# Layer-0 expert weights: the closing sum of each token group moved out of the weight stream into its own counted stream

A Trainium2 kernel in Tile, reviewed for correctness before it was run.

## The reference

~~~python
import numpy as np
import jax
import jax.numpy as jnp
def _softmax(x, axis=-1):
    return jax.nn.softmax(x, axis=axis)
def _gelu(x):
    return jax.nn.gelu(x, approximate=True)
def _silu(x):
    return jax.nn.silu(x)
def _sigmoid(x):
    return jax.nn.sigmoid(x)
def _layernorm(x, axis=-1, eps=1e-05):
    m = jnp.mean(x, axis=axis, keepdims=True)
    v = jnp.var(x, axis=axis, keepdims=True)
    return (x - m) / jnp.sqrt(v + eps)
def _scatter_add(tgt, idx, src, axis=0):
    return tgt.at[idx].add(src)
def _segment_sum(src, seg, n):
    return jax.ops.segment_sum(src, seg, n)
kernel_name = 'mk_seq_preln_d2_jaxref_r8_3889a9'
def setup_inputs(seed: int=0):
    np.random.seed(seed)
    _w = jnp.asarray
    def _L0_attn_setup():
        import jax, jax.numpy as jnp
        import numpy as np
        import math
        D_MODEL = 256
        NUM_HEAD = 16
        HEAD_DIM = D_MODEL // NUM_HEAD
        def _trunc_normal(key, shape, std):
            return jax.random.truncated_normal(key, -3.0, 3.0, shape, dtype=jnp.float32) * std
        key = jax.random.key(seed)
        kx, kp, ko = jax.random.split(key, 3)
        b, s = (4, 256)
        x = jax.random.normal(kx, (b, s, D_MODEL), dtype=jnp.float32)
        sigma_p = math.sqrt(2.0 / (D_MODEL + 3 * D_MODEL))
        w_project = _trunc_normal(kp, (3 * D_MODEL, D_MODEL), sigma_p)
        sigma_o = math.sqrt(2.0 / (D_MODEL + D_MODEL))
        w_out = _trunc_normal(ko, (D_MODEL, D_MODEL), sigma_o)
        return {'x': x, 'w_project': w_project, 'w_out': w_out}
    _L0_attn_in = _L0_attn_setup()
    def _L0_ffn_setup():
        import jax, jax.numpy as jnp
        import numpy as np
        TOP_K = 2
        key = jax.random.key(seed)
        k1, k2, k3, k4, k5 = jax.random.split(key, 5)
        B, S, H, O, E = (2, 128, 256, 256, 8)
        hidden_states = jax.random.normal(k1, (B, S, H), dtype=jnp.float32)
        router_w = jax.random.normal(k2, (O * E, H), dtype=jnp.float32) * 0.02
        router_b = jnp.zeros((O * E,), dtype=jnp.float32)
        expert_w = jax.random.normal(k3, (E, O, H), dtype=jnp.float32) * 0.02
        expert_b = jnp.zeros((E, O), dtype=jnp.float32)
        return {'hidden_states': hidden_states, 'router_w': router_w, 'router_b': router_b, 'expert_w': expert_w, 'expert_b': expert_b}
    _L0_ffn_in = _L0_ffn_setup()
    def _L1_attn_setup():
        import jax, jax.numpy as jnp
        import numpy as np
        NUM_HEADS = 16
        NUM_KV_HEADS = 4
        HEAD_DIM = 128
        HIDDEN = 256
        SEQ = 256
        BATCH = 2
        Q_PER_GROUP = NUM_HEADS // NUM_KV_HEADS
        GROUP_SIZE = (Q_PER_GROUP + 2) * HEAD_DIM
        TOTAL_PROJ = NUM_KV_HEADS * GROUP_SIZE
        key = jax.random.key(seed)
        k1, k2, k3 = jax.random.split(key, 3)
        x = jax.random.normal(k1, (SEQ, BATCH, HIDDEN), dtype=jnp.float32)
        w_qkv = jax.random.normal(k2, (TOTAL_PROJ, HIDDEN), dtype=jnp.float32) * 0.02
        w_proj = jax.random.normal(k3, (HIDDEN, NUM_HEADS * HEAD_DIM), dtype=jnp.float32) * 0.02
        return {'x': x, 'w_qkv': w_qkv, 'w_proj': w_proj}
    _L1_attn_in = _L1_attn_setup()
    def _L1_ffn_setup():
        import jax, jax.numpy as jnp
        import numpy as np
        BLOCK_SIZE = 32
        HIDDEN_SIZE = 256
        MLP_DIM = 2048
        NVFP4_LUT = jnp.array([0.0, 0.5, 1.0, 1.5, 2.0, 3.0, 4.0, 6.0, 0.0, -0.5, -1.0, -1.5, -2.0, -3.0, -4.0, -6.0], dtype=jnp.float32)
        def dequant_nvfp4(W_packed, scales, block=BLOCK_SIZE):
            N = W_packed.shape[0]
            low = W_packed & 15
            high = W_packed >> 4 & 15
            idx = jnp.stack([low, high], axis=-1).reshape(N, -1)
            vals = NVFP4_LUT[idx]
            K = vals.shape[1]
            vals = vals.reshape(N, K // block, block) * scales[:, :, None]
            return vals.reshape(N, K)
        key = jax.random.key(seed)
        ks = jax.random.split(key, 7)
        x = jax.random.normal(ks[0], (4, 32, HIDDEN_SIZE), dtype=jnp.float32)
        gate_W_packed = jax.random.randint(ks[1], (MLP_DIM, HIDDEN_SIZE // 2), 0, 32, dtype=jnp.int32)
        gate_scales = jax.random.uniform(ks[2], (MLP_DIM, HIDDEN_SIZE // BLOCK_SIZE), dtype=jnp.float32) * 0.1 + 0.001
        up_W_packed = jax.random.randint(ks[3], (MLP_DIM, HIDDEN_SIZE // 2), 0, 32, dtype=jnp.int32)
        up_scales = jax.random.uniform(ks[4], (MLP_DIM, HIDDEN_SIZE // BLOCK_SIZE), dtype=jnp.float32) * 0.1 + 0.001
        down_W_packed = jax.random.randint(ks[5], (HIDDEN_SIZE, MLP_DIM // 2), 0, 32, dtype=jnp.int32)
        down_scales = jax.random.uniform(ks[6], (HIDDEN_SIZE, MLP_DIM // BLOCK_SIZE), dtype=jnp.float32) * 0.1 + 0.001
        return {'x': x, 'gate_W_packed': gate_W_packed, 'gate_scales': gate_scales, 'up_W_packed': up_W_packed, 'up_scales': up_scales, 'down_W_packed': down_W_packed, 'down_scales': down_scales}
    _L1_ffn_in = _L1_ffn_setup()
    _d = {'L0_attn_x': _L0_attn_in['x'], 'L0_attn_w_project': _L0_attn_in['w_project'], 'L0_attn_w_out': _L0_attn_in['w_out'], 'L0_ffn_router_w': _L0_ffn_in['router_w'], 'L0_ffn_router_b': _L0_ffn_in['router_b'], 'L0_ffn_expert_w': _L0_ffn_in['expert_w'], 'L0_ffn_expert_b': _L0_ffn_in['expert_b'], 'L1_attn_w_qkv': _L1_attn_in['w_qkv'], 'L1_attn_w_proj': _L1_attn_in['w_proj'], 'L1_ffn_gate_W_packed': _L1_ffn_in['gate_W_packed'], 'L1_ffn_gate_scales': _L1_ffn_in['gate_scales'], 'L1_ffn_up_W_packed': _L1_ffn_in['up_W_packed'], 'L1_ffn_up_scales': _L1_ffn_in['up_scales'], 'L1_ffn_down_W_packed': _L1_ffn_in['down_W_packed'], 'L1_ffn_down_scales': _L1_ffn_in['down_scales']}
    _x0 = _d['L0_attn_x']
    _d['L0_attn_x'] = jax.random.normal(jax.random.fold_in(jax.random.key(seed), 1), (4, 512, 256), dtype=_x0.dtype)
    del _x0
    return _d
def reference(L0_attn_x, L0_attn_w_project, L0_attn_w_out, L0_ffn_router_w, L0_ffn_router_b, L0_ffn_expert_w, L0_ffn_expert_b, L1_attn_w_qkv, L1_attn_w_proj, L1_ffn_gate_W_packed, L1_ffn_gate_scales, L1_ffn_up_W_packed, L1_ffn_up_scales, L1_ffn_down_W_packed, L1_ffn_down_scales):
    def _L0_attn_ref(x, w_project, w_out):
        import jax, jax.numpy as jnp
        import numpy as np
        import math
        D_MODEL = 256
        NUM_HEAD = 16
        HEAD_DIM = D_MODEL // NUM_HEAD
        def _trunc_normal(key, shape, std):
            return jax.random.truncated_normal(key, -3.0, 3.0, shape, dtype=jnp.float32) * std
        b, s, d = x.shape
        qkv = jnp.einsum('bsd,od->bso', x, w_project)
        qkv = qkv.reshape(b, s, 3, NUM_HEAD, HEAD_DIM)
        qkv = jnp.transpose(qkv, (2, 0, 3, 1, 4))
        q, k, v = (qkv[0], qkv[1], qkv[2])
        att = jnp.einsum('bhqd,bhkd->bhqk', q, k) / math.sqrt(HEAD_DIM)
        causal = jnp.triu(jnp.ones((s, s), dtype=bool), k=1)
        att = jnp.where(causal[None, None, :, :], jnp.float32(-1000000000.0), att)
        att = jax.nn.softmax(att, axis=-1)
        out = jnp.einsum('bhqk,bhkd->bhqd', att, v)
        out = jnp.transpose(out, (0, 2, 1, 3)).reshape(b, s, d)
        return jnp.einsum('bsd,od->bso', out, w_out)
    def _L0_ffn_ref(hidden_states, router_w, router_b, expert_w, expert_b):
        import jax, jax.numpy as jnp
        import numpy as np
        TOP_K = 2
        B, S, H = hidden_states.shape
        E, O, _ = expert_w.shape
        T = B * S
        h = hidden_states.reshape(T, H)
        logits = (h @ router_w.T + router_b).reshape(T, O, E)
        probs = jax.nn.softmax(logits.astype(jnp.float32), axis=-1)
        w, sel = jax.lax.top_k(probs, TOP_K)
        w = w / jnp.sum(w, axis=-1, keepdims=True)
        w = w.astype(h.dtype)
        t_idx = jnp.arange(T)[:, None, None]
        c = jnp.zeros((T, E), dtype=h.dtype).at[t_idx, sel].add(w)
        expert_out = jnp.einsum('th,eoh->teo', h, expert_w) + expert_b[None, :, :]
        final = jnp.einsum('te,teo->to', c, expert_out)
        return final.reshape(B, S, O)
    def _L1_attn_ref(x, w_qkv, w_proj):
        import jax, jax.numpy as jnp
        import numpy as np
        NUM_HEADS = 16
        NUM_KV_HEADS = 4
        HEAD_DIM = 128
        HIDDEN = 256
        SEQ = 256
        BATCH = 2
        Q_PER_GROUP = NUM_HEADS // NUM_KV_HEADS
        GROUP_SIZE = (Q_PER_GROUP + 2) * HEAD_DIM
        TOTAL_PROJ = NUM_KV_HEADS * GROUP_SIZE
        s, b, _ = x.shape
        qkv = jnp.einsum('sbh,ph->sbp', x, w_qkv)
        qkv = qkv.reshape(s, b, NUM_KV_HEADS, GROUP_SIZE)
        q = qkv[..., :Q_PER_GROUP * HEAD_DIM].reshape(s, b, NUM_HEADS, HEAD_DIM)
        k = qkv[..., Q_PER_GROUP * HEAD_DIM:(Q_PER_GROUP + 1) * HEAD_DIM]
        v = qkv[..., (Q_PER_GROUP + 1) * HEAD_DIM:]
        q = q.transpose(1, 2, 0, 3)
        k = jnp.repeat(k.transpose(1, 2, 0, 3), Q_PER_GROUP, axis=1)
        v = jnp.repeat(v.transpose(1, 2, 0, 3), Q_PER_GROUP, axis=1)
        scale = 1.0 / jnp.sqrt(jnp.asarray(HEAD_DIM, dtype=x.dtype))
        scores = jnp.einsum('bhsd,bhtd->bhst', q, k) * scale
        attn = jax.nn.softmax(scores, axis=-1)
        out = jnp.einsum('bhst,bhtd->bhsd', attn, v)
        out = out.transpose(2, 0, 1, 3).reshape(s, b, NUM_HEADS * HEAD_DIM)
        return jnp.einsum('sbe,he->sbh', out, w_proj)
    def _L1_ffn_ref(x, gate_W_packed, gate_scales, up_W_packed, up_scales, down_W_packed, down_scales):
        import jax, jax.numpy as jnp
        import numpy as np
        BLOCK_SIZE = 32
        HIDDEN_SIZE = 256
        MLP_DIM = 2048
        NVFP4_LUT = jnp.array([0.0, 0.5, 1.0, 1.5, 2.0, 3.0, 4.0, 6.0, 0.0, -0.5, -1.0, -1.5, -2.0, -3.0, -4.0, -6.0], dtype=jnp.float32)
        def dequant_nvfp4(W_packed, scales, block=BLOCK_SIZE):
            N = W_packed.shape[0]
            low = W_packed & 15
            high = W_packed >> 4 & 15
            idx = jnp.stack([low, high], axis=-1).reshape(N, -1)
            vals = NVFP4_LUT[idx]
            K = vals.shape[1]
            vals = vals.reshape(N, K // block, block) * scales[:, :, None]
            return vals.reshape(N, K)
        B, S, H = x.shape
        xt = x.reshape(B * S, H)
        Wg = dequant_nvfp4(gate_W_packed, gate_scales)
        Wu = dequant_nvfp4(up_W_packed, up_scales)
        Wd = dequant_nvfp4(down_W_packed, down_scales)
        gate = jnp.einsum('th,nh->tn', xt, Wg)
        up = jnp.einsum('th,nh->tn', xt, Wu)
        gelu = jnp.tanh(0.7978845608028654 * (gate + 0.044715 * gate ** 3)) * gate * 0.5 + gate * 0.5
        inter = gelu * up
        out = jnp.einsum('tn,hn->th', inter, Wd)
        return out.reshape(B, S, H)
    x = L0_attn_x
    x = x + _L0_attn_ref(_layernorm(x, axis=-1), L0_attn_w_project, L0_attn_w_out)
    x = x + _L0_ffn_ref(_layernorm(x, axis=-1), L0_ffn_router_w, L0_ffn_router_b, L0_ffn_expert_w, L0_ffn_expert_b)
    x = x + _L1_attn_ref(_layernorm(x, axis=-1), L1_attn_w_qkv, L1_attn_w_proj)
    x = x + _L1_ffn_ref(_layernorm(x, axis=-1), L1_ffn_gate_W_packed, L1_ffn_gate_scales, L1_ffn_up_W_packed, L1_ffn_up_scales, L1_ffn_down_W_packed, L1_ffn_down_scales)
    return x
_drawn_inputs = setup_inputs
def setup_inputs(seed=0):
    import zlib
    import numpy as np
    out = dict(_drawn_inputs(seed))
    spreads = {'L0_ffn_router_b': (0.0, 0.1), 'L0_ffn_expert_b': (0.0, 0.1)}
    factors = {'L1_attn_w_qkv': 8.0, 'L1_attn_w_proj': 8.0}
    for name, (base, spread) in spreads.items():
        noise = np.random.default_rng([zlib.crc32(name.encode()), seed]).standard_normal(out[name].shape)
        drawn = base * np.exp(spread * noise) if base else spread * noise
        out[name] = jnp.asarray(drawn.astype(out[name].dtype))
    for name, factor in factors.items():
        out[name] = (out[name] * factor).astype(out[name].dtype)
    return out
~~~

## The kernel before

This version passed the check below.

Parts that the change does not touch are left out, as marked.

~~~python
from contextlib import ExitStack
import concourse.bass as bass
import concourse.tile as tile
from concourse import mybir
from concourse._compat import with_exitstack
from concourse.masks import make_identity
F32 = mybir.dt.float32
BF16 = mybir.dt.bfloat16
I32 = mybir.dt.int32
AF = mybir.ActivationFunctionType
ALU = mybir.AluOpType
AX = mybir.AxisListType
PSUM = bass.MemoryType.PSUM
P = 128
HID = 256
NS, NB = 4, 512
NT = 16
NC = 4
NBLK = 4
EPS = 1e-5
NEG = -1.0e30
NH0 = 16
NE = 8
NKV, HPK = 4, 4
SCALE1 = 1.0 / (128.0**0.5)
NJ = 8
# ... lines 27 to 45 left out
):
    nc = tc.nc
    const = ctx.enter_context(tc.tile_pool(name="const", bufs=1))
    xres = const.tile([P, NT, HID], F32, name="xres")
# ... lines 50 to 61 left out
    ident = const.tile([P, P], F32, name="ident")
    make_identity(nc, ident)
    minus_half = const.tile([P, 4], F32, name="minus_half")
    nc.vector.memset(minus_half, -0.5)
    half_t = const.tile([P, 1], F32, name="half_t")
    nc.vector.memset(half_t, 0.5)
    minus_12 = const.tile([P, 1], F32, name="minus_12")
    nc.vector.memset(minus_12, -12.0)
    last_16 = const.tile([P, 1], F32, name="last_16")
    nc.vector.tensor_scalar(last_16, ident[:, P - 1 : P], 16.0, None, ALU.mult)
    mask32 = const.tile([P, 32], F32, name="mask32")
# ... lines 73 to 75 left out
    fold8 = const.tile([P, 8], F32, name="fold8")
# ... lines 77 to 79 left out
    mask8 = const.tile([P, NS, 8], F32, name="mask8")
    nc.vector.tensor_copy(mask8, fold8.unsqueeze(1).to_broadcast([P, NS, 8]))
    dn = ctx.enter_context(ExitStack())
    ps_dn = dn.enter_context(tc.tile_pool(name="dn", bufs=2, space=PSUM))
    w_ffn0 = ctx.enter_context(ExitStack())
    wa = w_ffn0.enter_context(tc.tile_pool(name="w_ffn0", bufs=1, side="right"))
    rw = wa.tile([P, 2, NE, HID], F32, name="rw")
    ew = wa.tile([P, 2, NE, HID], F32, name="ew")
    b1 = w_ffn0.enter_context(tc.tile_pool(name="f0_1", bufs=1, side="right"))
    b2 = w_ffn0.enter_context(tc.tile_pool(name="f0_2", bufs=2, side="right"))
    b5 = w_ffn0.enter_context(tc.tile_pool(name="f0_5", bufs=8, side="right"))
    slot = 0
    def need(engine, cost, gap=0, cond=None):
        return engine, cost, gap, cond
    class Stream:
# ... lines 95 to 107 left out
    streams = []
    deferred = []
    def defer(emit, slots=1, last=False):
        deferred.append((slot + slots, emit, last))
    def emit_deferred(last):
        for due in [d for d in deferred if d[0] <= slot and d[2] == last]:
            deferred.remove(due)
            due[1]()
    left = {"PE": 0.0, "DVE": 0.0}
    def fill(**budget):
# ... lines 118 to 123 left out
        while again:
            again = False
            for stream in list(streams):
                while stream.ready(left):
                    engine, cost = stream.go()
                    left[engine] -= cost
                    again = True
                if stream.next is None:
                    streams.remove(stream)
        emit_deferred(True)
    normed = []
    def norm_pieces(j, pool, small, out, deinterleave=False, cond=None):
        yield need("DVE", 1.0, cond=lambda: not normed and (cond is None or cond()))
        normed.append(j)
        st = small.tile([P, 4, 6], F32, tag="ln_st", name=f"ln_st{j}")
        mv = small.tile([P, 4, 2], F32, tag="ln_mv", name=f"ln_mv{j}")
        rs = small.tile([P, 4], F32, tag="ln_rs", name=f"ln_rs{j}")
# ... lines 141 to 146 left out
        v = small.tile([P, 4], F32, tag="rs_v", name=f"rs_v{j}")
        nc.vector.tensor_scalar(v, mv[:, :, 1], EPS, None, ALU.add)
        nc.gpsimd.tensor_tensor(rs, v, minus_half, ALU.pow)
        xn = pool.tile([P, 4, HID], F32, tag="xn", name=f"xn{j}")
        for t in range(4):
            if t % 2 == 0:
                yield need("DVE", 0.9, not t)
            src, dst = xres[:, 4 * j + t, :], xn[:, t, :]
            if deinterleave:
                src = src.rearrange("p (k two) -> p two k", two=2)
                dst = dst.rearrange("p (two k) -> p two k", two=2)
            nc.vector.tensor_scalar(
                dst, src, mv[:, t, 0:1], rs[:, t : t + 1], ALU.subtract, ALU.mult
            )
        out.append(xn)
# ... lines 162 to 167 left out
    def transposed(xn, hc, ps_pool, tag, name):
        ps = ps_pool.tile([P, 4, P], F32, tag=tag, name=name)
# ... lines 170 to 172 left out
    def normed_T(j, pool, small, ps_pool, tag, deinterleave=False, out_pool=None):
        xn = layernorm(j, pool, small, deinterleave)
        xT = (out_pool or pool).tile([P, 2, 512], F32, tag="xT", name=f"xT{j}")
# ... lines 176 to 179 left out
    def add_residual(g, ps):
        nc.vector.tensor_tensor(xres[:, g, :], xres[:, g, :], ps, ALU.add)
    xTs = {}
    def dense(ps, g, w, pair):
# ... lines 184 to 191 left out
    def fold_pieces():
        for i, w in enumerate((rw, ew)):
            for c in range(4):
                yield need(
                    "DVE", 1.4, 1, cond=lambda i=i, c=c: slot >= loaded.get((i, c), slot) + 3
                )
                ps = ps_dn.tile([P, 2, HID], F32, tag="dn", name=f"fold{i}_{c}")
# ... lines 199 to 202 left out
                for hc in range(2):
                    to = w[:, hc, 2 * c : 2 * c + 2]
                    nc.vector.tensor_tensor(to, to, ps, ALU.add)
                folded.add((i, c))
    logits, weights, halves = {}, {}, {}
    products_left = 8 * NT
    def hidden_pieces(b):
        out = []
        done = (4 * b - 5, 1)
        last = b == NBLK - 1
        yield from norm_pieces(b, b1, b2, out, cond=lambda: b < 2 or done in halves)
        xT = b2.tile([P, 2, 512], F32, tag="xT", name=f"xT{b}")
        for hc in range(2):
            yield need("PE", 0.5, 0 if hc else 1 + last)
            ps = transposed(out[0], hc, ps_dn, "dn", f"xT_ps{b}_{hc}")
            ps = ps.rearrange("p t q -> p (t q)")
            if hc:
                nc.scalar.activation(xT[:, hc, :], ps, AF.Identity, bias=last_16)
            else:
                nc.scalar.copy(xT[:, hc, :], ps)
        normed.clear()
        xTs[b] = xT
    def logit_pieces():
        nonlocal products_left
        for g in range(NT):
            for pair in range(4):
                yield need(
                    "PE", 1.85,
                    cond=lambda g=g, pair=pair, at=(g - 0.9 + 0.22 * pair if g > 1 else 0.0):
                    g // 4 in xTs and (0, pair) in folded and (g < 2 or g - 2 in weights) and made() >= at,
                )
                if not pair:
                    lg = b2.tile([P, NE, HID], F32, tag="lg", name=f"lg{g}")
                ps = ps_dn.tile([P, 512], F32, tag="dn", name=f"lg_ps{g}_{pair}")
# ... lines 237 to 240 left out
                )
            logits[g] = lg, slot
    def result_pieces():
        nonlocal products_left
        for h in range(NT):
            for pair in range(4):
                yield need(
                    "PE", 1.85,
                    cond=lambda h=h, pair=pair: (1, pair) in folded
                    and h in weights and weights[h][1] < slot
                    and (pair < 2 or added.get((h, 0), slot) < slot)
                    and (pair or not h or added.get((h - 1, 1), slot) < slot)
                    and (made() >= h + 1 + 0.22 * pair or not logits),
                )
                c = weights[h][0]
                if pair % 2 == 0:
                    part = b1.tile([P, 4, HID], F32, tag="part", name=f"part{h}_{pair}")
                ps = ps_dn.tile([P, 2, HID], F32, tag="dn", name=f"eo{h}_{pair}")
# ... lines 259 to 266 left out
    def made():
        return steps_made / 17
    def counted(pieces):
        nonlocal steps_made
        for piece in pieces:
            yield piece
            steps_made += 1
    added = {}
    def addition_pieces():
        for g in range(NT):
            for half in range(2):
                yield need(
                    "DVE", 1.55,
                    cond=lambda k=(g, half): k in halves and halves[k][1] < slot,
                )
                part = halves[g, half][0]
                tt = nc.vector.tensor_tensor
                tt(part[:, 0:2], part[:, 0:2], part[:, 2:4], ALU.add)
                tt(part[:, 0], part[:, 0], part[:, 1], ALU.add)
                tt(xres[:, g, :], xres[:, g, :], part[:, 0], ALU.add)
                added[g, half] = slot
    def weight_pieces():
        tt, stt = nc.vector.tensor_tensor, nc.vector.scalar_tensor_tensor
        lessers = []
        for g in range(NT):
            yield need("DVE", 1.25, cond=lambda: g in logits and logits[g][1] < slot)
            d = logits[g][0]
            hi4 = b1.tile([P, 4, HID], F32, tag="hi4", name=f"hi4_{g}")
            lo4 = b1.tile([P, 4, HID], F32, tag="lo4", name=f"lo4_{g}")
            m2 = b1.tile([P, HID], F32, tag="m2", name=f"m2_{g}")
            gap = b1.tile([P, HID], F32, tag="gap", name=f"gap_{g}")
            th = b1.tile([P, HID], F32, tag="th", name=f"th_{g}")
            w1 = b1.tile([P, HID], F32, tag="w1", name=f"w1_{g}")
            c1 = b2.tile([P, NE], F32, tag="c1", name=f"c1_{g}")
            sums = b2.tile([P, NE + 1], F32, tag="sums", name=f"sums_{g}")
            tt(hi4, d[:, 0:4], d[:, 4:8], ALU.max)
            yield need("DVE", 1.25)
            tt(lo4, d[:, 0:4], d[:, 4:8], ALU.min)
            yield need("DVE", 1.4)
            lo2, hi2 = lo4[:, 0:2], lo4[:, 2:4]
            tt(lo2, lo2, lo4[:, 2:4], ALU.max)
            tt(hi2, hi4[:, 0:2], hi4[:, 2:4], ALU.max)
            yield need("DVE", 1.4)
            tt(hi4[:, 0:2], hi4[:, 0:2], hi4[:, 2:4], ALU.min)
            tt(lo2, lo2, hi4[:, 0:2], ALU.max)
            yield need("DVE", 1.7)
            tt(gap, hi2[:, 0], hi2[:, 1], ALU.min)
            tt(m2, lo2[:, 0], lo2[:, 1], ALU.max)
            tt(m2, m2, gap, ALU.max)
            tt(gap, hi2[:, 0], hi2[:, 1], ALU.max)
            tt(gap, gap, m2, ALU.subtract)
            def lesser(th=th, gap=gap, w1=w1):
                nc.scalar.activation(th, gap, AF.Tanh, scale=0.5)
                nc.scalar.activation(w1, th, AF.Identity, bias=half_t, scale=0.5)
                lessers.append(th)
            defer(lesser, 2)
            for e in (0, 4):
                yield need("DVE", 1.25)
                tt(
                    d[:, e : e + 4], d[:, e : e + 4],
                    m2.unsqueeze(1).to_broadcast([P, 4, HID]), ALU.subtract,
                )
            yield need("DVE", 0.7, 1, cond=lambda: lessers)
            lessers.clear()
            owing = b5.tile([P, HID], F32, tag="owing", name=f"owing_{g}_")
            nc.vector.tensor_scalar(gap, gap, 0.0, -1.0, ALU.is_equal, ALU.mult)
            stt(owing, th, -1.0, gap, ALU.add, ALU.add)
            nc.vector.memset(sums[:, NE : NE + 1], 0.0)
            for e in range(NE):
                def sum_up(e=e, owing=owing, sums=sums, g=g):
                    spare = b2.tile([P, HID], BF16, tag="spare", name=f"spare_{g}_{e}")
                    nc.scalar.activation(
                        spare, owing, AF.Relu, scale=-1.0, accum_out=sums[:, e : e + 1]
                    )
                defer(sum_up, last=slot % 2 == 1)
                yield need("DVE", 0.95, cond=lambda: len(deferred) < 6)
                junk = b2.tile([P, HID], BF16, tag="junk", name=f"junk_{g}_{e}")
                stt(junk, d[:, e], 0.0, w1, ALU.is_gt, ALU.mult, accum_out=c1[:, e : e + 1])
                if e < NE - 1:
                    less = b5.tile([P, HID], F32, tag="owing", name=f"owing_{g}_{e}")
                    stt(less, d[:, e], 0.0, owing, ALU.is_equal, ALU.add)
                    owing = less
            yield need("DVE", 0.3, cond=lambda: not any(due[2] for due in deferred))
            tt(sums[:, :NE], sums[:, :NE], sums[:, 1:], ALU.subtract)
            stt(c1, sums[:, :NE], 0.5, c1, ALU.mult, ALU.add)
            weights[g] = c1, slot
            del logits[g]
    normed_first = []
    with ExitStack() as l0:
        w0 = l0.enter_context(tc.tile_pool(name="w_l0", bufs=1))
        a1 = l0.enter_context(tc.tile_pool(name="l0_1", bufs=1))
        a2 = l0.enter_context(tc.tile_pool(name="l0_2", bufs=2))
        a3 = l0.enter_context(tc.tile_pool(name="l0_3", bufs=3))
        ps_sc = l0.enter_context(tc.tile_pool(name="l0_sc", bufs=5, space=PSUM))
        ps_mm = l0.enter_context(tc.tile_pool(name="l0_mm", bufs=1, space=PSUM))
        wp = w0.tile([P, 2, 768], F32, name="wp")
        for hc in range(2):
            eng = nc.sync if hc else nc.scalar
            eng.dma_start(out=wp[:, hc, :], in_=w_project[hc * P : (hc + 1) * P, :])
        qk = w0.tile([P, 4, NBLK + 2, NS, P], F32, name="qk")
        maxes = [w0.tile([P, 4, 32], F32, name=f"mx{i}") for i in range(2)]
        va = w0.tile([P, NBLK * NS * NH0 * 17 + 15], F32, name="va")
        per_block = NS * NH0 * 17
        wo = w0.tile([P, 2, HID], F32, name="wo")
        def blank(j, i):
            if i == 4:
                to = va.shape[1] if j == NBLK - 1 else (j + 1) * per_block
                nc.gpsimd.memset(va[:, j * per_block : to], 1.0)
            else:
                nc.gpsimd.tensor_copy(
                    qk[:, i, j].rearrange("p s q -> p (s q)"),
# ... lines 378 to 385 left out
        ident_h = w0.tile([P, P], BF16, name="ident_h")
        nc.gpsimd.tensor_copy(ident_h, ident)
        later = w0.tile([P, P], BF16, name="later")
# ... lines 389 to 393 left out
        bs = b1.tile([P, 2, 512], F32, tag="hi4", name="bs")
# ... lines 395 to 397 left out
        rows = b1.tile([P, 12, P], BF16, tag="part", name="rows")
        sel = rows[:, :8]
        bp = rows[:, 8:].rearrange("p i q -> p (i q)")
        def blanks(xn):
            after = b2.tile([P, 1], F32, tag="rs_v", name="after")
# ... lines 403 to 406 left out
        def split_biases():
            d = bs[0:96, 0]
            br = b1.tile([P, 512], F32, tag="lo4", name="br")[0:96]
            bh = b1.tile([P, 512], BF16, tag="th", name="bh")[0:96]
            nc.gpsimd.memset(bp, 0.0)
            nc.gpsimd.tensor_scalar(d, d, 0.0625, None, ALU.mult)
            nc.gpsimd.tensor_tensor(d, d, bs[0:96, 1], ALU.subtract)
            nc.gpsimd.tensor_copy(bh, d)
            nc.gpsimd.tensor_copy(bp[0:32], bh[0:32])
            nc.gpsimd.tensor_tensor(br, d, bh, ALU.subtract)
            nc.gpsimd.tensor_copy(bh, br)
            nc.gpsimd.tensor_copy(bp[32:64], bh[32:64])
            nc.gpsimd.tensor_tensor(br, br, bh, ALU.subtract)
            nc.gpsimd.tensor_copy(bp[64:96], br[64:96])
            for i in range(8):
# ... lines 422 to 430 left out
        def project(j, xT, half, stage, i):
            at = 256 * (1 - i) + 128 * half
            ps = ps_dn.tile([P, 512], F32, tag="dn", name=f"qk_ps{j}_{half}_{i}")
# ... lines 434 to 439 left out
            if i:
                to = 4 + j % 2
                for r in range(8):
                    h = 32 * (r % 4)
                    eng = nc.scalar if j == 0 and r % 2 else nc.sync
                    eng.dma_start(
                        out=qk[h + 4 : h + 20, 2 * half + r // 4, j : to + 1 : to - j].rearrange(
# ... lines 447 to 450 left out
        def values(j, xT, s):
            ps = ps_dn.tile([P, 2, HID], F32, tag="dn", name=f"v_ps{j}_{s}")
# ... lines 453 to 463 left out
        def inputs_T(j, xn, xT):
            for hc in range(2):
                yield need("PE", 0.5, 1 - hc)
                ps = transposed(xn, hc, ps_dn, "dn", f"x0_ps{j}_{hc}")
                copy = nc.vector.tensor_copy if j == 1 else nc.scalar.copy
                copy(
                    xT[:, hc].rearrange("p s (g b) -> p s g b", b=8),
# ... lines 471 to 475 left out
        def projections(j, xT):
            if j > 1:
                for s in (0, 2):
                    yield need("PE", 1.75, 1, cond=lambda: blanked > 5 * j - 10)
                    values(j, xT, s)
            for half in range(2):
                if j or half:
                    stage = a1.tile([P, 2, 512], F32, tag="stage", name=f"stage{j}_{half}")
                else:
                    stage = unused("stage0", "p (i q) -> p i q", i=2)
                for i in range(2):
                    yield need(
                        "PE", 1.75, 0 if half or i else 1,
                        cond=lambda: j < 2 or done >= 8 * j - 12 and blanked >= 5 * j - 5,
                    )
                    project(j, xT, half, stage, i)
                if half == (not j) and j < 2:
                    for s in (0, 2):
                        yield need("PE", 1.75)
                        values(j, xT, s)
        def prepare(j):
            out = []
            yield from norm_pieces(
                j, b1, b2, out, cond=lambda: j == 2 or inputs[2].next is None
            )
            xT = a1.tile([P, 2, NS, P], F32, tag="xT0", name=f"xT0_{j}")
            yield from inputs_T(j, out[0], xT)
            yield from projections(j, xT)
        def unused(name, pattern, **sizes):
            tile = b2.tile([P, NE, HID], F32, tag="lg", name=name)
            return tile.rearrange("p e o -> p (e o)")[:, :1024].rearrange(pattern, **sizes)
        AHEAD = 400
# ... lines 508 to 512 left out
        NBT = len(batches)
# ... lines 514 to 516 left out
        def greatest(n):
            j, s, gs = batches[n]
            nk = (j + 1) * P
            tiles = [ps_sc.tile([P, 512], F32, tag="sc", name=f"s1_{n}_{h}") for h in range(4)]
# ... lines 521 to 529 left out
        def mask(n):
            j, s, gs = batches[n]
            nk, nb = (j + 1) * P, len(gs)
            tiles = open_scores.pop(n)
            for ps in tiles:
                nc.tensor.matmul(
# ... lines 536 to 544 left out
        def shift(n):
            j, s, gs = batches[n]
            ps = ps_mm.tile([P, P], F32, tag="mm", name=f"mxT_{n}")
            nc.tensor.transpose(ps, maxes[n % 2].rearrange("p h g -> p (h g)"), ident)
            g, nb = gs[0], len(gs)
            q = qk[:, g : g + nb, 4 + j % 2, s, :]
            nc.vector.tensor_tensor(
                q, q, ps.unsqueeze(1).to_broadcast([P, nb, P]), ALU.subtract
            )
        powers_of = {}
        def powers(n):
            j, s, gs = batches[n]
            nk, nb = (j + 1) * P, len(gs)
            tiles = [ps_sc.tile([P, 512], F32, tag="sc", name=f"s2_{n}_{h}") for h in range(4)]
            for b, g in enumerate(gs):
# ... lines 560 to 569 left out
            for pair in range(2):
                pt = a3.tile([P, 2, 512], F32, tag="pt", name=f"pt_{n}_{pair}")
# ... lines 572 to 587 left out
        def mixed(n):
            j, s, gs = batches[n]
            nb = len(gs)
            av = ps_mm.tile([P, 4, P], F32, tag="mm", name=f"av_{n}")
            for b, g in enumerate(gs):
                for c in range(j + 1):
                    for r in range(4):
                        at = c * per_block + (s * NH0 + 4 * g + r) * 17
                        of = (b * (j + 1) + c) * P
                        nc.tensor.matmul(
                            av[32 * r : 32 * r + 32, b], lhsT=va[:, at : at + 32],
                            rhs=powers_of[n][r // 2][:, r % 2, of : of + P],
                            start=b == 0 and c == 0, stop=b == nb - 1 and c == j,
                        )
            del powers_of[n]
            if gs[0] == 0:
                avs_of[j, s] = a2.tile([P, 4, P], F32, tag="avs", name=f"avs_{j}_{s}")
            nc.scalar.copy(avs_of[j, s][:, gs[0] : gs[0] + nb], av[:, :nb])
        aTs = {}
        def divided(j, s):
            yield need("PE", 0.5, 1)
            avs = avs_of.pop((j, s))
            ps = ps_dn.tile([P, NH0, 32], F32, tag="dn", name=f"av_T{j}_{s}")
            for g in range(4):
# ... lines 612 to 614 left out
            rden = a2.tile([P, NH0], F32, tag="rden", name=f"rden_{j}_{s}")
            oq = a1.tile([P, NH0, 16], F32, tag="oq", name=f"oq_{j}_{s}")
            left["DVE"] -= 0.7
            nc.vector.reciprocal(rden, ps[:, :, 16])
            nc.vector.tensor_tensor(
                oq, ps[:, :, 0:16], rden.unsqueeze(2).to_broadcast([P, NH0, 16]), ALU.mult
            )
            yield need("PE", 0.3, 1, cond=lambda: slot % 2)
            if not s:
                aTs[j] = a1.tile([P, 2, 16, NS, 8], F32, tag="aT", name=f"aT{j}")
            ps = ps_dn.tile([P, 2, P], F32, tag="dn", name=f"oq_T{j}_{s}")
# ... lines 626 to 632 left out
            for t in (0, 2):
                yield need("PE", 1.75, 1 if j or not t else 0)
                ps = ps_dn.tile([P, 2, HID], F32, tag="dn", name=f"o0_{j}_{t}")
                for i in range(2):
                    for k in range(2):
                        nc.tensor.matmul(
                            ps[:, i],
                            lhsT=aTs[j][:, k, 4 * (t + i) : 4 * (t + i) + 4].rearrange(
                                "p g s b -> p (g s b)"
                            ),
                            rhs=wo[:, k, :], start=k == 0, stop=k == 1,
                        )
                if j:
                    yield need("DVE", 0.7, 1)
                both = xres[:, 4 * j + t : 4 * j + t + 2, :]
                nc.vector.tensor_tensor(both, both, ps, ALU.add)
            fold_at = streams.index(fold) if fold in streams else len(streams) - 4
            streams.insert(fold_at if j else 0, Stream(hidden_pieces(j)))
        ps = ps_mm.tile([P, 4, P], F32, tag="mm", name="idle")
        for i in range(3):
            nc.tensor.matmul(
                ps.rearrange("p b q -> p (b q)"), lhsT=ident, rhs=wp[:, 0, :512],
                start=not i, stop=i == 2,
            )
        load_x(1)
        nc.sync.dma_start(out=wo, in_=w_out.rearrange("(k p) o -> p k o", p=P))
        both = [[], []]
        for j in range(2):
            for piece in norm_pieces(j, b1, b2, both[j]):
                pass
            normed.clear()
            if not j:
                blanks(both[0][0])
                xT = a1.tile([P, 2, NS, P], F32, tag="xT0", name="xT0_0")
                for piece in inputs_T(0, both[0][0], xT):
                    pass
        for i in range(5):
            blank(1, i)
        split_biases()
        for piece in projections(0, xT):
            pass
        xT = unused("xT0_1", "p (h s q) -> p h s q", h=2, s=NS)
        for piece in inputs_T(1, both[1][0], xT):
            pass
        greatest(0)
        mask(0)
        inputs = {1: Stream(projections(1, xT))}
        done = blanked = 0
        fold = Stream(fold_pieces())
        streams += [
            inputs[1], fold, Stream(addition_pieces()), Stream(counted(weight_pieces())),
            Stream(result_pieces()), Stream(logit_pieces()),
        ]
        for n in range(NBT):
            j, s, gs = batches[n]
            if n in (1, 7):
                to = 2 if n == 1 else 3
                inputs[to] = Stream(prepare(to))
                streams.insert(0, inputs[to])
            if n + 1 < NBT and batches[n + 1][0] != j:
                while inputs[j + 1].next is not None:
                    fill(PE=2.0, DVE=2.0)
            with tc.high_priority(offset=AHEAD):
                if n + 1 < NBT:
                    greatest(n + 1)
                shift(n)
                if n + 1 < NBT:
# ... lines 700 to 705 left out
            done += 1
            if n and batches[n - 1][2][-1] == 3:
                streams.insert(0, Stream(divided(*batches[n - 1][:2])))
            fill(PE=(2.4, 2.4, 2.2, 2.0)[j], DVE=2.6)
            if n < 4:
                w, dram = (rw, router_w) if n < 2 else (ew, expert_w)
                for i in range(4):
                    load_pair(w, dram, 4 * n % 8 + i)
                    loaded[n // 2, (4 * n % 8 + i) // 2] = slot
            for _ in range(1 + (n < 2) if blanked < 10 else 0):
                blank(2 + blanked // 5, (blanked + 4) % 5)
                blanked += 1
            if n in (0, 2):
                load_x(n // 2 + 2)
        mixed(NBT - 1)
        streams.insert(0, Stream(norm_pieces(0, b1, b2, normed_first)))
        last = Stream(divided(*batches[NBT - 1][:2]))
        streams.insert(0, last)
        while last.next is not None:
            fill(PE=2.0, DVE=2.6)
    def dequant_pieces(pool, once, n, packed, scales, to, defer=defer):
        wi = pool.tile([P, 2, HID], I32, tag="dq_w", name=f"dq_w{n}")
        sc = pool.tile([P, 2, HID], F32, tag="dq_s", name=f"dq_s{n}")
# ... lines 729 to 732 left out
        mi = once.tile([P, 2, 2, HID], I32, tag="dq_m", name=f"dq_m{n}")
        si = once.tile([P, 2, 2, HID], I32, tag="dq_i", name=f"dq_i{n}")
        a = once.tile([P, 2, 2, HID], F32, tag="dq_a", name=f"dq_a{n}")
        over = once.tile([P, 2, 2, HID], F32, tag="dq_b", name=f"dq_b{n}")
        sign = once.tile([P, 2, 2, HID], F32, tag="dq_c", name=f"dq_c{n}")
        ts, stt, tt = (
            nc.vector.tensor_scalar, nc.vector.scalar_tensor_tensor, nc.vector.tensor_tensor
        )
        yield need("DVE", 0.9)
        ts(mi[:, :, 0], wi, 7, None, ALU.bitwise_and)
        ts(mi[:, :, 1], wi, 4, 7, ALU.logical_shift_right, ALU.bitwise_and)
        defer(lambda: nc.scalar.activation(over, mi, AF.Relu, bias=minus_12, scale=2.0))
        yield need("DVE", 0.9)
        ts(si[:, :, 0], wi, 8, None, ALU.bitwise_and)
        ts(si[:, :, 1], wi, 4, 8, ALU.logical_shift_right, ALU.bitwise_and)
        defer(lambda: nc.scalar.activation(sign, si, AF.Identity, bias=half_t, scale=-0.125), 2)
        yield need("DVE", 1.25)
        stt(a, mi, 4.0, mi, ALU.max, ALU.add)
        yield need("DVE", 1.25, 1)
        stt(a, a, -4.0, over, ALU.add, ALU.add)
        yield need("DVE", 1.25, 1)
        tt(a, a, sign, ALU.mult)
        yield need("DVE", 1.3)
        tt(to, a, sc.unsqueeze(2).to_broadcast([P, 2, 2, HID]), ALU.mult)
    firsts = []
    def gate_up(ps, w, xT, jj, par):
# ... lines 759 to 763 left out
    with ExitStack() as l1:
        wb = l1.enter_context(tc.tile_pool(name="w_l1", bufs=1))
        wqkv = wb.tile([P, 2, NKV, HPK + 2, P], F32, name="wqkv")
# ... lines 767 to 775 left out
        wpj = wb.tile([P, NKV * HPK, HID], F32, name="wpj")
        nc.sync.dma_start(out=wpj, in_=w_proj.rearrange("(e p) h -> p e h", p=P))
        c1 = l1.enter_context(tc.tile_pool(name="l1_1", bufs=1))
        c2 = l1.enter_context(tc.tile_pool(name="l1_2", bufs=2))
        ps_a = l1.enter_context(tc.tile_pool(name="l1_a", bufs=4, space=PSUM))
        ps_y = l1.enter_context(tc.tile_pool(name="l1_y", bufs=1, space=PSUM))
        seen = mask8.rearrange("p s b -> p (s b)").unsqueeze(1).to_broadcast([P, 16, 32])
        state = {}
        def into_T(out, to, name):
            for hc in range(2):
                yield need("PE", 0.5, 0 if hc else 2)
                ps = transposed(out[0], hc, ps_dn, "dn", f"{name}_ps{hc}")
                nc.scalar.copy(to[:, hc, :], ps.rearrange("p t q -> p (t q)"))
            normed.clear()
        def start_pieces(j):
            out = [] if j else normed_first
            if j:
                yield from norm_pieces(j, c1, c1, out, cond=lambda: (4 * j + 3, 1) in added)
            xT = c2.tile([P, 2, 512], F32, tag="xT", name=f"xT1_{j}")
            yield from into_T(out, xT, f"xT1_{j}")
            v = c2.tile([P, 4, NKV, P], F32, tag="v", name=f"v{j}")
            for t in range(4):
                yield need("PE", 1.75, 0 if t else 1)
                ps = ps_dn.tile([P, 512], F32, tag="dn", name=f"v1_ps{j}_{t}")
                for hc in range(2):
# ... lines 801 to 806 left out
        def project1(p, h):
            j, kv = divmod(p, NKV)
            xT = state[j][0]
            if not h:
                qT = c1.tile([P, HPK, 512], F32, tag="qT", name=f"qT{p}")
                kT = c1.tile([P, 512], F32, tag="kT", name=f"kT1_{p}")
                state["qk"] = qT, kT
            qT, kT = state["qk"]
            ps = ps_dn.tile([P, 512], F32, tag="dn", name=f"qk1_ps{p}_{h}")
            for hc in range(2):
# ... lines 817 to 819 left out
                )
            nc.scalar.copy(kT if h == HPK else qT[:, h, :], ps)
        def score(p):
            qT, kT = state.pop("qk")
            ps = ps_dn.tile([P, 4, HPK, 32], F32, tag="dn", name=f"s1_{p}")
            for t in range(4):
# ... lines 826 to 832 left out
        def softmax_1(p):
            ps = state.pop("s")
            sm = c1.tile([P, 16, 32], F32, tag="sm", name=f"sm{p}")
            nc.vector.transpose(
                sm.rearrange("p i k -> p (i k)"), ps.rearrange("p t h q -> p (t h q)")
            )
            nc.vector.tensor_tensor(sm, sm, seen, ALU.mult)
            sc = c1.tile([P, 16, 4], F32, tag="sc", name=f"sc{p}")
            nc.vector.tensor_reduce(
                sc.rearrange("p i s -> p (i s)"),
                sm.rearrange("p i (s b) -> p (i s) b", b=8), AX.X, ALU.add,
            )
            mx = c1.tile([P, 16], F32, tag="mx", name=f"mx1_{p}")
            ex = c1.tile([P, 16, 4], F32, tag="ex", name=f"ex{p}")
            nc.vector.tensor_reduce(mx, sc, AX.X, ALU.max)
            nc.vector.tensor_tensor(
                sc, sc, mx.unsqueeze(2).to_broadcast([P, 16, 4]), ALU.subtract
            )
            state["ex"] = ex, mx, sc
# ... lines 852 to 854 left out
        def softmax_2(p):
            ex, mx, _ = state.pop("ex")
            nc.vector.tensor_reduce(mx, ex, AX.X, ALU.add)
            nc.vector.reciprocal(mx, mx)
            nc.vector.tensor_tensor(
                ex, ex, mx.unsqueeze(2).to_broadcast([P, 16, 4]), ALU.mult
            )
            full = c1.tile([P, 16, NS, 8], F32, tag="full", name=f"full{p}")
            nc.vector.tensor_tensor(
                full.rearrange("p i s b -> p (i s) b"),
                ex.rearrange("p i s -> p (i s)").unsqueeze(2).to_broadcast([P, 64, 8]),
                fold8.unsqueeze(1).to_broadcast([P, 64, 8]), ALU.mult,
            )
            pT = c1.tile([P, 4, HPK, 32], F32, tag="pT", name=f"pT{p}")
# ... lines 869 to 872 left out
        def mix(p):
            j, kv = divmod(p, NKV)
            v, pT = state[j][1], state.pop("p")
            avs = [
                ps_a.tile([P, 4, HPK, 32], F32, tag="a", name=f"a_{p}_{c}") for c in range(NC)
# ... lines 878 to 884 left out
            oT = c2.tile([P, HPK, 512], F32, tag="oT", name=f"oT{p}")
            oq = oT.rearrange("p h (t c q) -> p c t h q", c=NC, q=32)
            state["o"] = oT
            state["a"] = [lambda c=c: nc.scalar.copy(oq[:, c], avs[c]) for c in range(NC)]
        def mixed_out(n):
            for _ in range(n):
                state["a"].pop(0)()
        def output(p, t):
            j, kv = divmod(p, NKV)
            ys = state[j][2]
            if not kv and t % 2 == 0:
                ys.append(ps_y.tile([P, 2, HID], F32, tag=f"y{t // 2}", name=f"o1_{j}_{t}"))
            last = kv == NKV - 1
            for h in range(HPK):
                nc.tensor.matmul(
                    ys[t // 2][:, t % 2], lhsT=state["o"][:, h, t * P : (t + 1) * P],
                    rhs=wpj[:, HPK * kv + h, :],
                    start=kv == 0 and h == 0 and t % 2 == 0,
                    stop=last and h == HPK - 1 and t % 2 == 1,
                )
        def residuals(j):
            for i in range(2):
                both = xres[:, 4 * j + 2 * i : 4 * j + 2 * i + 2, :]
                nc.vector.tensor_tensor(both, both, state[j][2][i], ALU.add)
        def first_pieces(xT):
            out = []
# ... lines 911 to 923 left out
        def first_products():
            for w in range(2):
                ps = ps_dn.tile([P, 512], F32, tag="dn", name=f"gu_first{w}")
                gate_up(ps, w, x_first, 0, 0)
                firsts.append(ps)
        NP = NBLK * NKV
# ... lines 930 to 933 left out
        LAST = 2 * NKV
# ... lines 935 to 937 left out
        for p in range(-1, NP):
# ... lines 939 to 941 left out
            if (NT - 1, 1) in added and not freed:
                freed = True
                w_ffn0.close()
                wc = ctx.enter_context(tc.tile_pool(name="w_ffn1", bufs=1, side="right"))
                wgu = wc.tile([P, 2, 2, NJ, 2 * P], F32, name="wgu")
                x_first = wc.tile([P, 2, 512], F32, name="x_first")
                dq = l1.enter_context(tc.tile_pool(name="l1_dq", bufs=2))
                dq1 = l1.enter_context(tc.tile_pool(name="l1_dq1", bufs=1))
# ... lines 950 to 989 left out
    with ExitStack() as f1:
        wd_p = f1.enter_context(tc.tile_pool(name="f1_w", bufs=1))
        d2 = f1.enter_context(tc.tile_pool(name="f1_2", bufs=2))
        d1 = f1.enter_context(tc.tile_pool(name="f1_1", bufs=1))
        d3 = f1.enter_context(tc.tile_pool(name="f1_3", bufs=3))
        ps_gu = f1.enter_context(tc.tile_pool(name="f1_gu", bufs=2, space=PSUM))
        ps_o = f1.enter_context(tc.tile_pool(name="f1_o", bufs=2, space=PSUM))
        wd = wd_p.tile([P, NJ, 2, HID], F32, name="wd")
        def inner(j):
            xT = normed_T(j, d2, d2, ps_dn, "dn", deinterleave=True) if j else x_first
            it = d2.tile([P, NJ, 2, 512], F32, tag="it", name=f"it{j}")
            for jj in range(NJ):
                for par in range(2):
# ... lines 1003 to 1006 left out
                    else:
                        gp = ps_gu.tile([P, 512], F32, tag="g", name=f"g_{n}")
                        up = ps_gu.tile([P, 512], F32, tag="u", name=f"u_{n}")
                        gate_up(gp, 0, xT, jj, par)
                        gate_up(up, 1, xT, jj, par)
                    sq = d3.tile([P, 512], F32, tag="sq", name=f"sq_{n}")
                    th = d3.tile([P, 512], F32, tag="th", name=f"th_{n}")
# ... lines 1014 to 1033 left out
        def down(j, it):
            for t in range(4):
                ps = ps_o.tile([P, HID], F32, tag="o", name=f"y_{j}_{t}")
# ... lines 1037 to 1052 left out
def kernel(**inputs):
# ... lines 1054 to 1088 left out
    for name, m in laid.items():
        m = np.ascontiguousarray(m)
        arrays[f"in_{name}"] = m
        args.append(
            nc.dram_tensor(
# ... lines 1094 to 1096 left out
    args.append(nc.dram_tensor("out_0", (P, NT, HID), F32, kind="ExternalOutput").ap())
# ... lines 1098 to 1103 left out
~~~

## The change

The closing step of each group's expert weights combines the VectorE sums in `c1` with the ScalarE sums in `sums`. It used to sit at the end of `weight_pieces`, so the next group could not start while deferred ScalarE sums were outstanding. The change moves it to a new stream, `total_pieces`, which runs once all eight sums of a group have been issued, counted in `summed_up`. `weight_pieces` then goes straight on to the next group, and VectorE stays busy.

~~~diff
--- before.py
+++ after.py
@@ -331,27 +331,33 @@
             owing = b5.tile([P, HID], F32, tag="owing", name=f"owing_{g}_")
             nc.vector.tensor_scalar(gap, gap, 0.0, -1.0, ALU.is_equal, ALU.mult)
             stt(owing, th, -1.0, gap, ALU.add, ALU.add)
             nc.vector.memset(sums[:, NE : NE + 1], 0.0)
+            summed_up[g] = [c1, sums, 0]
             for e in range(NE):
                 def sum_up(e=e, owing=owing, sums=sums, g=g):
                     spare = b2.tile([P, HID], BF16, tag="spare", name=f"spare_{g}_{e}")
                     nc.scalar.activation(
                         spare, owing, AF.Relu, scale=-1.0, accum_out=sums[:, e : e + 1]
                     )
+                    summed_up[g][2] += 1
                 defer(sum_up, last=slot % 2 == 1)
                 yield need("DVE", 0.95, cond=lambda: len(deferred) < 6)
                 junk = b2.tile([P, HID], BF16, tag="junk", name=f"junk_{g}_{e}")
                 stt(junk, d[:, e], 0.0, w1, ALU.is_gt, ALU.mult, accum_out=c1[:, e : e + 1])
                 if e < NE - 1:
                     less = b5.tile([P, HID], F32, tag="owing", name=f"owing_{g}_{e}")
                     stt(less, d[:, e], 0.0, owing, ALU.is_equal, ALU.add)
                     owing = less
-            yield need("DVE", 0.3, cond=lambda: not any(due[2] for due in deferred))
-            tt(sums[:, :NE], sums[:, :NE], sums[:, 1:], ALU.subtract)
-            stt(c1, sums[:, :NE], 0.5, c1, ALU.mult, ALU.add)
+            del logits[g]
+    summed_up = {}
+    def total_pieces():
+        for g in range(NT):
+            yield need("DVE", 0.3, cond=lambda: g in summed_up and summed_up[g][2] == NE)
+            c1, sums, _ = summed_up.pop(g)
+            nc.vector.tensor_tensor(sums[:, :NE], sums[:, :NE], sums[:, 1:], ALU.subtract)
+            nc.vector.scalar_tensor_tensor(c1, sums[:, :NE], 0.5, c1, ALU.mult, ALU.add)
             weights[g] = c1, slot
-            del logits[g]
     normed_first = []
     with ExitStack() as l0:
         w0 = l0.enter_context(tc.tile_pool(name="w_l0", bufs=1))
         a1 = l0.enter_context(tc.tile_pool(name="l0_1", bufs=1))
@@ -645,9 +651,9 @@
                 if j:
                     yield need("DVE", 0.7, 1)
                 both = xres[:, 4 * j + t : 4 * j + t + 2, :]
                 nc.vector.tensor_tensor(both, both, ps, ALU.add)
-            fold_at = streams.index(fold) if fold in streams else len(streams) - 4
+            fold_at = streams.index(fold) if fold in streams else len(streams) - 5
             streams.insert(fold_at if j else 0, Stream(hidden_pieces(j)))
         ps = ps_mm.tile([P, 4, P], F32, tag="mm", name="idle")
         for i in range(3):
             nc.tensor.matmul(
@@ -679,10 +685,10 @@
         inputs = {1: Stream(projections(1, xT))}
         done = blanked = 0
         fold = Stream(fold_pieces())
         streams += [
-            inputs[1], fold, Stream(addition_pieces()), Stream(counted(weight_pieces())),
-            Stream(result_pieces()), Stream(logit_pieces()),
+            inputs[1], fold, Stream(addition_pieces()), Stream(counted(total_pieces())),
+            Stream(counted(weight_pieces())), Stream(result_pieces()), Stream(logit_pieces()),
         ]
         for n in range(NBT):
             j, s, gs = batches[n]
             if n in (1, 7):
~~~

## The check

The check is the build for the chip, then a run in the instruction-level simulator with its race detector on. The run must end, and the outputs must be finite and agree with the reference within bounds. The ways it can end:

A. it passes
B. a data race: two accesses to the same memory (SBUF, PSUM or DRAM) that nothing orders, a PSUM bank conflict among them
C. a semaphore race: a wait that different increments can meet, or an increment or clear that is not ordered with a wait and can change what the wait sees
D. deadlock or hang: instructions wait on each other for ever, whether the build finds the cycle, the simulator stops, or the run times out
E. NaN or inf turns up in an output or on the way
F. wrong values: finite, but they differ from the reference by more than the check allows
G. a read of memory that was never written or still holds another tile's data, or an access out of bounds
H. the build refuses the kernel: no space, an operand or instruction that the hardware rules do not allow, or a check of the builder such as low-precision accumulation
I. the chip stops the program with an error

## The review, before the run

The streams are Python generators, so the order in which pieces run is the program order from which Tile derives its dependencies. Tile makes a read wait for a write only if the write was emitted first. The main question is which emission orders the new condition permits.

**`c1` (least trusted).** There are two writers: `stt(junk, ..., accum_out=c1[:, e : e + 1])` once per expert, and the closing `scalar_tensor_tensor(c1, sums[:, :NE], 0.5, c1, ...)`, which reads all eight columns. Previously both were in one generator, so column 7 always came first. Now the closing step waits only for `summed_up[g][2] == NE`, which counts `sum_up` calls. It says nothing about the `junk` instructions.

For each `e`, `defer(sum_up, ...)` comes before `yield need("DVE", 0.95, ...)`, and `accum_out=c1[:, e : e + 1]` comes after that yield. So the eighth `sum_up` is queued when the e=6 piece ends, and the e=7 piece may wait for a later slot.

- Suppose e=6 runs in even slot s and the VectorE budget runs out there. `last` is False and the sum is due at s+1.
- The non-`last` emission must come before the stream loop in `fill`, in lines not shown, because `emit_deferred(True)` closes the function. At the start of slot s+1 the count becomes 8.
- Sums queued in odd slot s-1 were flushed at the end of s, so nothing else holds the count back.
- The list order is `counted(total_pieces())`, then `counted(weight_pieces())`. The total costs 0.3 and runs first, before `c1[:, 7:8]` has been written.

The closing step then reads one unwritten column. For g=0 or 1 that is fresh memory, filled with NaN. For g≥2 the slot last held `c1_{g-2}`, and column 7 still belongs to that tile, which the simulator refuses. Even if the read were tolerated, the e=7 piece would later overwrite column 7 without its `0.5 * sums` term.

If e=6 runs in an odd slot, the sum comes out at the end of s+1. That is safe only if the e=7 piece gets budget in s+1.

**How likely it is.** An expert piece costs 0.95 and the L0 budget is 2.6, so a slot boundary falls between e=6 and e=7 for about 0.37 of groups. Half of those have the bad parity, about 0.18 per group over 16 groups. The old closing wait tended to tie group starts to slot parity, and that tie is now gone. Other VectorE streams and `len(deferred) < 6` can also delay e=7. Only a fortunate fixed phase would avoid the case.

**Checked and found safe**
- `sums`: all eight column writes are emitted before the total, because the count is raised inside `sum_up` after the activation. The extra column's memset precedes them.
- Closures: `sum_up` binds `g`, `owing` and `sums` as defaults. The `total_pieces` lambda reads `g` while its generator is suspended. `summed_up` exists before any stream is built.
- `made()`: 16 counted weight pieces plus 1 total piece still make 17 per group.
- Two-slot tags `sums`, `lg`: logits of g require `g - 2 in weights`, so at most two groups are open.
- `owing`, 8 slots, 8 tiles per group: the sums that read them are emitted within a slot or two. No cyclic wait appears.
- `gap`, `th`, `w1`, `m2`: one generator, still in sequence. `lessers` is still cleared per group.
- Earlier `del logits[g]`: `not logits` can become true sooner, but `result_pieces` still needs `h in weights`.
- `len(streams) - 5` matches the five tail streams.
- PSUM tiles, shapes and dtypes are unchanged, and no semaphore is written by hand.

Chances: A 0.24, B 0.02, C 0.01, D 0.04, E 0.13, F 0.11, G 0.42, H 0.02, I 0.01

Forecast: G

## The result

The version read memory that it had not written, or went out of bounds.

~~~text
RuntimeError: Attempt to read data for sbuf tensor c1_4_3038 (id: 310) accessed memory that's potentially conflicting with
  - c1_2_2278 (line 300, id: 217)
~~~

## The repair

A later version passed the same check. Against the failing version:

~~~diff
--- before.py
+++ after.py
@@ -291,20 +291,20 @@
         for g in range(NT):
             yield need("DVE", 1.25, cond=lambda: g in logits and logits[g][1] < slot)
             d = logits[g][0]
             hi4 = b1.tile([P, 4, HID], F32, tag="hi4", name=f"hi4_{g}")
             lo4 = b1.tile([P, 4, HID], F32, tag="lo4", name=f"lo4_{g}")
             m2 = b1.tile([P, HID], F32, tag="m2", name=f"m2_{g}")
             gap = b1.tile([P, HID], F32, tag="gap", name=f"gap_{g}")
             th = b1.tile([P, HID], F32, tag="th", name=f"th_{g}")
             w1 = b1.tile([P, HID], F32, tag="w1", name=f"w1_{g}")
-            c1 = b2.tile([P, NE], F32, tag="c1", name=f"c1_{g}")
-            sums = b2.tile([P, NE + 1], F32, tag="sums", name=f"sums_{g}")
+            c1 = b5.tile([P, NE], F32, tag="c1", name=f"c1_{g}")
+            sums = b5.tile([P, NE + 1], F32, tag="sums", name=f"sums_{g}")
             tt(hi4, d[:, 0:4], d[:, 4:8], ALU.max)
             yield need("DVE", 1.25)
             tt(lo4, d[:, 0:4], d[:, 4:8], ALU.min)
             yield need("DVE", 1.4)
             lo2, hi2 = lo4[:, 0:2], lo4[:, 2:4]
             tt(lo2, lo2, lo4[:, 2:4], ALU.max)
             tt(hi2, hi4[:, 0:2], hi4[:, 2:4], ALU.max)
             yield need("DVE", 1.4)
             tt(hi4[:, 0:2], hi4[:, 0:2], hi4[:, 2:4], ALU.min)
@@ -346,19 +346,19 @@
                 stt(junk, d[:, e], 0.0, w1, ALU.is_gt, ALU.mult, accum_out=c1[:, e : e + 1])
                 if e < NE - 1:
                     less = b5.tile([P, HID], F32, tag="owing", name=f"owing_{g}_{e}")
                     stt(less, d[:, e], 0.0, owing, ALU.is_equal, ALU.add)
                     owing = less
             del logits[g]
     summed_up = {}
     def total_pieces():
         for g in range(NT):
-            yield need("DVE", 0.3, cond=lambda: g in summed_up and summed_up[g][2] == NE)
+            yield need("DVE", 0.3, cond=lambda: g in summed_up and g not in logits and summed_up[g][2] == NE)
             c1, sums, _ = summed_up.pop(g)
             nc.vector.tensor_tensor(sums[:, :NE], sums[:, :NE], sums[:, 1:], ALU.subtract)
             nc.vector.scalar_tensor_tensor(c1, sums[:, :NE], 0.5, c1, ALU.mult, ALU.add)
             weights[g] = c1, slot
     normed_first = []
     with ExitStack() as l0:
         w0 = l0.enter_context(tc.tile_pool(name="w_l0", bufs=1))
         a1 = l0.enter_context(tc.tile_pool(name="l0_1", bufs=1))
         a2 = l0.enter_context(tc.tile_pool(name="l0_2", bufs=2))
~~~

## Which parts matter

Each of these was run through the same check:

- only the part of the repair at lines 300 to 301 (from `c1 = b2.tile([P, NE], F32, tag="c1", name=f"c1_{g}")`) of the failing version: read memory that it had not written, or went out of bounds ("RuntimeError: Attempt to read data for sbuf tensor c1_4_3038 (id: 310) accessed memory that's partially uninitialized")
- only the part of the repair at lines 355 to 355 (from `yield need("DVE", 0.3, cond=lambda: g in summed_up and summed_up[g][2]`) of the failing version: passed the check

## Why

The fault is the condition of the new stream: `yield need("DVE", 0.3, cond=lambda: g in summed_up and summed_up[g][2] == NE)`. It counts only the ScalarE sums, but the closing instruction reads all of `c1` as well as `sums`. The VectorE instructions that fill `c1`, one column per expert through `accum_out=c1[:, e : e + 1]`, are not counted at all.

Before the change, one generator emitted both. All eight `c1` columns came before the closing step in program order, and only the ScalarE sums needed a condition. Moving the closing step into `total_pieces` dropped that implicit order.

The gap is exactly one column wide. Resuming the e=6 piece emits `c1[:, 6:7]`. The loop then goes on to e=7, calls `defer(sum_up, ...)` and stops at `yield need("DVE", 0.95, ...)`. The eighth sum is now queued while the instruction for `c1[:, 7:8]` lies behind the yield. If that sum is emitted and `total_pieces` goes before the e=7 piece, the count is 8 with only columns 0 to 6 emitted. The list places `total_pieces` ahead of `weight_pieces`.

Tile orders a read only after writes already emitted, so nothing makes `scalar_tensor_tensor(c1, sums[:, :NE], 0.5, c1, ...)` wait for column 7.

The message fits. Tile `c1_4` is group 4, since the name is `f"c1_{g}"`. The pool `b2` has two slots, so `c1_4` has the slot of `c1_2`. The column not yet written still belongs to `c1_2`, hence "potentially conflicting with" that tile. The e=7 instruction, emitted later, would have replaced column 7 and lost its `0.5 * sums` term.

The repair that counts is `g not in logits`. `del logits[g]` stands after the expert loop, in the same resumption that emits the e=7 `junk` instruction. Once `g` has left `logits`, all eight columns are in program order, and the count still covers all eight sums. This is a cure: the missing order is restored, and that part alone passed.

Moving `c1` and `sums` to `b5` does not repair the fault. Alone it fails on the same tile with "partially uninitialized". With eight slots, group 4's tile has a slot that no earlier `c1` has used, so the unwritten column belongs to no other tile. The different wording for the same read shows that slot reuse was not the cause. Two slots pass once the condition is right. What the wider pool is for is not shown.

The runs do not show the slot number at which it happened. They also do not show whether parity of the deferred sum or another delay of the e=7 piece opened the gap in group 4. That the missing column is number 7 follows from the code; the message does not name it. No group before 4 was reported.

## On a chip

Yes, by the code: nothing in the kernel would stop the read, and column 7 of that group's `c1` would end without its `0.5 * sums` term, or be used with stale contents, so the output could be wrong with no error. This rests on the code alone; no chip run is shown.

## The review in hindsight

The forecast was right in letter and cause. The deciding step was following one resumption of `weight_pieces` from yield to yield: "the eighth `sum_up` is queued when the e=6 piece ends, and the e=7 piece may wait for a later slot". Together with the stream order, that gave the unwritten column. The prediction that for later groups the slot would still belong to `c1_{g-2}` is what the message says of `c1_4` and `c1_2`.

One flaw is real. For fresh memory the review spoke only of NaN, and gave E 0.13. The run with only the pool change shows that the tool refuses a partly unwritten read there too, as "partially uninitialized", so that route points to G rather than to E. The figure of 0.18 per group was an estimate from budgets, and no run shows slot numbers that would test it.

## What to carry to other kernels

When a closing step is moved out of a generator into its own stream, list every operand it reads and check that the new condition covers every writer of each one. A count on one engine's writes does not show that all of another engine's writes have been emitted. Trace one resumption from yield to yield: work queued before a yield can be emitted while the instruction after that yield has not been. If more buffers change the message from a conflict with an older tile to uninitialized data, look for a write of the tile itself that is missing or emitted after the read.
